# A change to a kernel

A Trainium2 kernel in Tile for eight cores. Each change is traced through the code before it is run; then its result is given, and at the end why.

## The inputs

From the reference program:

~~~python
kernel_name = 'mk_macaron_d1_jaxref_r8_08ded8'
~~~

The reference program's inputs, by name, type and shape, before any split over the cores:

~~~text
L0_attn_x: bfloat16 [8, 512, 256]
L0_attn_w_q: bfloat16 [256, 2048]
L0_attn_w_kv: bfloat16 [256, 1024]
L0_attn_w_dense: bfloat16 [2048, 256]
L0_ffn_sim_matrix: bfloat16 [256, 16]
L0_ffn_gates: bfloat16 [16]
L0_ffn_q_proj: bfloat16 [16, 256, 128]
L0_ffn_k_proj: bfloat16 [16, 256, 128]
L0_ffn_v_proj: bfloat16 [16, 256, 128]
L0_ffn_o_proj: bfloat16 [16, 128, 256]
~~~

## The kernel

This version passes the check below.

~~~python
from concourse import mybir, bass
from concourse.libnrt import PhysicalAddress, get_dma_mask_from_physical, logical_to_physical_core_id
F32 = mybir.dt.float32
BF = mybir.dt.bfloat16
FP16 = mybir.dt.float16
FR = mybir.dt.float32r
A = mybir.ActivationFunctionType
OP = mybir.AluOpType
AX = mybir.AxisListType
P = 128
T = 4
C = 256
E = 16
H = 128
S = 512
GROUPS = 4
HPG = 4
HEADS = 16
EPS = 1e-5
SCALE = 128.0 ** -0.5
NEG = -1.0e30
LN2 = 0.6931471805599453
def input_shard_spec():
    return {"L0_attn_x": (("core_a", "core_b", "hbm"), None, None)}
def kernel(tc, ins, outs):
    nc = tc.nc
    x_in = ins["L0_attn_x"]
    out = outs[0]
    with tc.sbuf_pool(name="const", bufs=1) as cp, tc.sbuf_pool(name="work", bufs=1) as wp, tc.sbuf_pool(name="rot", bufs=2) as rp, tc.psum_pool(name="ps", bufs=1) as pp, tc.tile_pool(name="dr", bufs=1, space=bass.MemoryType.DRAM) as dp:
        TAGS = {"U": 2, "B": 2, "C": 2, "D": 2}
        def ps(shape=(P, 512), dt=F32, name="ps", tag="C"):
            return pp.tile(list(shape), dt, name=name, tag=tag, bufs=TAGS[tag])
        x0 = cp.tile([P, T, C], BF, name="x0")
        nc.sync.dma_start(out=x0[:], in_=x_in[0].rearrange("(t p) c -> p t c", p=P))
        sim = cp.tile([P, 2, E], BF, name="sim")
        nc.scalar.dma_start(out=sim[:], in_=ins["L0_ffn_sim_matrix"][:, :].rearrange("(p t) e -> p t e", t=2))
        gat = cp.tile([P, E], BF, name="gat")
        nc.scalar.dma_start(out=gat[:], in_=ins["L0_ffn_gates"][:].partition_broadcast(P))
        W = cp.tile([P, 3, E, 2, H], BF, name="W")
        for c4 in range(4):
            for j, n in enumerate("qkv"):
                src = ins[f"L0_ffn_{n}_proj"][c4 * 4:(c4 + 1) * 4].rearrange("e (p t) h -> p e t h", t=2)
                nc.sync.dma_start(out=W[:, j, c4 * 4:(c4 + 1) * 4], in_=src)
        O = cp.tile([P, E, C], BF, name="O")
        nc.sync.dma_start(out=O[:], in_=ins["L0_ffn_o_proj"][:, :, :].rearrange("e h c -> h e c"))
        Wq = cp.tile([P, 2, HEADS * H], BF, name="Wq")
        nc.sync.dma_start(out=Wq[:], in_=ins["L0_attn_w_q"][:, :].rearrange("(p t) e -> p t e", t=2))
        Wkv = cp.tile([P, 2, 2 * GROUPS * H], BF, name="Wkv")
        nc.sync.dma_start(out=Wkv[:], in_=ins["L0_attn_w_kv"][:, :].rearrange("(p t) e -> p t e", t=2))
        Wd = cp.tile([P, HEADS, C], BF, name="Wd")
        nc.sync.dma_start(out=Wd[:], in_=ins["L0_attn_w_dense"][:, :].rearrange("(h d) c -> d h c", d=P))
        nc.scalar.preload_act_table_set("natural_log_exp_and_others")
        idf = cp.tile([P, P], F32, name="idf")
        nc.gpsimd.memset(idf[:], 0.0)
        nc.gpsimd.affine_select(idf[:], idf[:], pattern=[[1, P]], compare_op=OP.not_equal, fill=1.0, base=0, channel_multiplier=-1)
        idb = cp.tile([P, P], BF, name="idb")
        nc.gpsimd.tensor_copy(idb[:], idf[:])
        idh = cp.tile([P, P], FP16, name="idh")
        nc.gpsimd.tensor_copy(idh[:], idf[:])
        maskn = cp.tile([P, P], BF, name="maskn")
        nc.gpsimd.memset(maskn[:], 0.0)
        nc.gpsimd.affine_select(maskn[:], maskn[:], pattern=[[-1, P]], compare_op=OP.is_ge, fill=NEG, base=0, channel_multiplier=1)
        ones = cp.tile([P, P], F32, name="ones")
        nc.gpsimd.memset(ones[:], 1.0)
        oneb = cp.tile([P, 1], BF, name="oneb")
        nc.gpsimd.memset(oneb[:], 1.0)
        b10 = cp.tile([P, 1], F32, name="b10")
        nc.gpsimd.memset(b10[:], 10.0 * LN2)
        def bc_t(ap, n):
            return ap.unsqueeze(1).to_broadcast([P, n, E])
        def bc_e(ap, n):
            return ap.unsqueeze(2).to_broadcast([P, n, E])
        def ln_stats(src, nm, tiles):
            n = len(tiles)
            mv = wp.tile([P, n, 2], F32, name=f"mv_{nm}")
            for k, i in enumerate(tiles):
                st = rp.tile([P, 6], F32, name=f"st_{nm}", tag="bnst", bufs=4)
                nc.vector.bn_stats(st[:], src[:, i, :])
                nc.vector.bn_aggr(mv[:, k, :], st[:])
            vv = wp.tile([P, 2, n], F32, name=f"vv_{nm}")
            nc.vector.tensor_scalar(vv[:, 0, :], mv[:, :, 1], EPS, None, OP.add)
            rv = wp.tile([P, n], F32, name=f"rv_{nm}")
            nc.vector.reciprocal(rv[:], vv[:, 0, :])
            nc.vector.scalar_tensor_tensor(rv[:], mv[:, :, 1], float(C), rv[:], OP.mult, OP.mult)
            nc.vector.tensor_scalar(vv[:, 1, :], rv[:], 1e-24, float(2.0 ** 50), OP.max, OP.mult)
            ee = wp.tile([P, 2, n], F32, name=f"ee_{nm}")
            nc.scalar.activation(ee[:], vv[:], A.Ln)
            nc.scalar.activation(ee[:], ee[:], A.Exp, scale=-0.5)
            return mv, ee
        def route(raw, mv, ee, nm, first, n):
            rawv = raw.rearrange("p (t e) -> p t e", e=E)
            f = wp.tile([P, n], F32, name=f"f_{nm}")
            fi = wp.tile([P, n, E], F32, name=f"fi_{nm}")
            sg = wp.tile([P, n, E], F32, name=f"sg_{nm}")
            if first:
                nc.vector.scalar_tensor_tensor(f[:], ee[:, 1, :], float(2.0 ** 25), ee[:, 0, :], OP.mult, OP.mult)
            else:
                nc.vector.tensor_scalar(f[:], ee[:, 1, :], float(2.0 ** 25), None, OP.mult)
            nc.vector.tensor_tensor(fi[:], bc_t(isim[:], n), bc_e(f[:], n), OP.mult)
            if first:
                for i in range(n):
                    nc.vector.scalar_tensor_tensor(sg[:, i, :], simst[:, 1, :], mv[:, i, 0:1], fi[:, i, :], OP.mult, OP.mult)
                nc.vector.tensor_tensor(sg[:], sg[:], bc_t(sig[:], n), OP.add)
                sub = sg[:]
            else:
                sub = bc_t(sig[:], n)
            L = wp.tile([P, n, E], F32, name=f"L_{nm}")
            nc.vector.tensor_tensor(L[:], rawv, fi[:], OP.mult)
            nc.vector.tensor_tensor(L[:], L[:], sub, OP.subtract)
            mx = wp.tile([P, n], F32, name=f"mx_{nm}")
            nc.vector.tensor_reduce(mx[:], L[:], axis=AX.X, op=OP.max)
            mp = wp.tile([P, n], F32, name=f"mp_{nm}")
            nc.vector.tensor_scalar(mp[:], mx[:], 0.0, None, OP.max)
            G = wp.tile([P, n, E], F32, name=f"G_{nm}")
            nc.vector.scalar_tensor_tensor(G[:], L[:], 0.0, bc_e(mp[:], n), OP.max, OP.subtract)
            w = wp.tile([P, n, E], F32, name=f"w_{nm}")
            nc.scalar.activation(w[:], G[:], A.Exp)
            ina = wp.tile([P, n], F32, name=f"ina_{nm}")
            nc.vector.tensor_scalar(ina[:], mx[:], 0.0, None, OP.is_le)
            fb = wp.tile([P, n, E], F32, name=f"fb_{nm}")
            top = wp.tile([P, n, 8], F32, name=f"top_{nm}")
            for i in range(n):
                nc.vector.max(top[:, i, :], L[:, i, :])
            nc.vector.memset(top[:, :, 2:8], 3.0e38)
            for i in range(n):
                nc.vector.match_replace(fb[:, i, :], in_to_replace=top[:, i, :], in_values=L[:, i, :], imm_value=1.0e38)
            nc.vector.scalar_tensor_tensor(fb[:], fb[:], 1.0e38, bc_e(ina[:], n), OP.is_equal, OP.mult)
            M = wp.tile([P, n, E], F32, name=f"M_{nm}")
            nc.vector.scalar_tensor_tensor(M[:], L[:], 0.0, fb[:], OP.is_gt, OP.max)
            nc.vector.tensor_tensor(w[:], w[:], M[:], OP.mult)
            sm = wp.tile([P, n], F32, name=f"sm_{nm}")
            nc.vector.tensor_reduce(sm[:], w[:], axis=AX.X, op=OP.add)
            nc.vector.reciprocal(sm[:], sm[:])
            nc.vector.tensor_tensor(w[:], w[:], bc_e(sm[:], n), OP.mult)
            return w
        x0T = wp.tile([P, 2, S], BF, name="x0T")
        raw1 = []
        def x0_in(p):
            pt = ps((P, 2, 2, P), BF, name="x0T_ps")
            for u in range(2):
                for t in range(2):
                    nc.tensor.transpose(pt[:, t, u, :], x0[:, 2 * p + u, t::2], idb[:])
            nc.scalar.copy(x0T[:, :, p * 256:(p + 1) * 256], pt[:].rearrange("p t u k -> p t (u k)"))
            r = ps((P, 2, E), F32, name="raw1")
            for u in range(2):
                i = 2 * p + u
                for t in range(2):
                    nc.tensor.matmul(r[:, u, :], lhsT=x0T[:, t, i * P:(i + 1) * P], rhs=sim[:, t, :], start=(t == 0), stop=(t == 1))
            raw1.append(r)
        ET = mybir.EngineType
        ms = tc.manual_schedule(engines={ET.PE, ET.Activation, ET.DVE})
        ms.__enter__()
        simf = cp.tile([P, 2, 2, E], F32, name="simf")
        nc.vector.tensor_tensor(simf[:, :, 0, :], sim[:], sim[:], OP.mult)
        nc.vector.tensor_copy(simf[:, :, 1, :], sim[:])
        x0_in(0)
        st1 = [ln_stats(x0, "a0", (0, 1))]
        cs_ps = ps(name="cs_ps")
        for t in range(2):
            nc.tensor.matmul(cs_ps[:, 0:2 * E], lhsT=ones[:], rhs=simf[:, t].rearrange("p a e -> p (a e)"), start=(t == 0), stop=(t == 1))
        simst = cp.tile([P, 2, E], F32, name="simst")
        nc.vector.tensor_scalar(simst[:, 0, :], cs_ps[:, 0:E], 1e-24, None, OP.max)
        nc.vector.tensor_copy(simst[:, 1, :], cs_ps[:, E:2 * E])
        isim = cp.tile([P, E], F32, name="isim")
        nc.scalar.activation(isim[:], simst[:, 0, :], A.Ln, scale=float(2.0 ** 20))
        nc.scalar.activation(isim[:], isim[:], A.Exp, scale=-0.5, bias=b10[:])
        sig = cp.tile([P, E], F32, name="sig")
        nc.vector.tensor_scalar(sig[:], gat[:], -1.0, 80.0, OP.mult, OP.min)
        nc.scalar.activation(sig[:], sig[:], A.Exp)
        nc.vector.tensor_scalar(sig[:], sig[:], 1.0, None, OP.add)
        nc.vector.reciprocal(sig[:], sig[:])
        wr1 = wp.tile([P, T, E], F32, name="wr1")
        wm1 = wp.tile([P, T, E], F32, name="wm1")
        wh1 = wp.tile([P, T, E], F32, name="wh1")
        def route1(p):
            mv, ee = st1[p]
            w1 = route(raw1[p][:].rearrange("p t e -> p (t e)"), mv, ee, f"a{p}", True, 2)
            sl = slice(2 * p, 2 * p + 2)
            nc.vector.tensor_tensor(wr1[:, sl], w1[:], bc_e(ee[:, 0, :], 2), OP.mult)
            return lambda: (
                nc.vector.scalar_tensor_tensor(wm1[:, sl], wr1[:, sl], -1.0, bc_e(mv[:, :, 0], 2), OP.mult, OP.mult),
                nc.vector.tensor_scalar(wh1[:, sl], w1[:], 0.5, None, OP.mult))
        later = [route1(0)]
        x0_in(1)
        ms.__exit__(None, None, None)
        f1 = wp.tile([P, 4096], F32, name="f1", tag="sh")
        acc = f1[:, 0:1536].rearrange("p (t c) -> p t c", t=T)
        accP = f1[:, 1536:3072].rearrange("p (t c) -> p t c", t=T)
        x1P = f1[:, 3072:4096].rearrange("p (t c) -> p t c", t=T)
        pool_first = [True] * T
        def qkv_unit(i, e, first):
            pt = ps((P, 3, H), F32, name="P_ps", tag="U" if (e + i // 2) % 2 else "B")
            for t in range(2):
                nc.tensor.matmul(pt[:], lhsT=x0T[:, t, i * P:(i + 1) * P], rhs=W[:, :, e, t, :], start=(t == 0), stop=(t == 1))
            pf = pt[:].rearrange("p j h -> p (j h)")
            ws = wr1[:, i, e:e + 1]
            if e % 3 == 1 or e == 15:
                if pool_first[i]:
                    nc.scalar.activation(accP[:, i, :], pf, A.Copy, scale=ws)
                    pool_first[i] = False
                else:
                    tmp = rp.tile([P, 3 * H], F32, name="tmpP", tag="tmpP", bufs=4)
                    nc.scalar.activation(tmp[:], pf, A.Copy, scale=ws)
                    nc.gpsimd.tensor_tensor(accP[:, i, :], accP[:, i, :], tmp[:], OP.add)
            elif first:
                nc.vector.tensor_scalar(acc[:, i, :], pf, ws, None, OP.mult)
            else:
                nc.vector.scalar_tensor_tensor(acc[:, i, :], pf, ws, acc[:, i, :], OP.mult, OP.add)
        qT1 = wp.tile([P, S], F32, name="qT1")
        kT1 = wp.tile([P, S], F32, name="kT1")
        def qkv_finish(i):
            cp_ = ps((P, 3 * H), F32, name="corr_ps")
            nc.tensor.matmul(cp_[:], lhsT=wmT[:, i * P:(i + 1) * P], rhs=cswT[:], start=True, stop=True)
            nc.vector.tensor_tensor(acc[:, i, :], cp_[:], acc[:, i, :], OP.add)
            nc.vector.tensor_tensor(acc[:, i, :], accP[:, i, :], acc[:, i, :], OP.add)
            tp = ps((P, 2, P), F32, name="qkT_ps")
            for j in range(2):
                nc.tensor.transpose(tp[:, j, :], acc[:, i, j * H:(j + 1) * H], idf[:])
            nc.scalar.copy(qT1[:, i * P:(i + 1) * P], tp[:, 0, :])
            nc.scalar.copy(kT1[:, i * P:(i + 1) * P], tp[:, 1, :])
        def softmax_rows(sc, L, pdst, nm, norm=True):
            mx = rp.tile([P, 1], F32, name=f"smx_{nm}", tag="smx", bufs=8)
            nc.vector.tensor_reduce(mx[:], sc[:, 0:L], axis=AX.X, op=OP.max)
            nc.vector.tensor_scalar(mx[:], mx[:], -SCALE, None, OP.mult)
            sm = rp.tile([P, 1], F32, name=f"ssm_{nm}", tag="ssm", bufs=8)
            nc.scalar.activation(pdst, sc[:, 0:L], A.Exp, bias=mx[:], scale=SCALE, accum_out=sm[:])
            nc.vector.reciprocal(sm[:], sm[:])
            if norm:
                nc.vector.tensor_scalar(pdst, pdst, sm[:], None, OP.mult)
            return sm
        aoTh = wp.tile([P, S], BF, name="aoTh")
        aoTl = wp.tile([P, S], BF, name="aoTl")
        def ffn1_attn(i):
            L = (i + 1) * P
            sc = ps(name="sc1")
            if i:
                nc.tensor.matmul(sc[:, 0:i * P], lhsT=qT1[:, i * P:(i + 1) * P], rhs=kT1[:, 0:i * P], start=True, stop=True)
            nc.tensor.matmul(sc[:, i * P:L], lhsT=qT1[:, i * P:(i + 1) * P], rhs=kT1[:, i * P:L], start=True, stop=False)
            nc.tensor.matmul(sc[:, i * P:L], lhsT=idb[:], rhs=maskn[:], start=False, stop=True)
            pr = rp.tile([P, S], F32, name="pr1", tag="pr1", bufs=2)
            rs = softmax_rows(sc, L, pr[:, 0:L], "f1", norm=False)
            nc.vector.tensor_scalar(wh1[:, i, :], wh1[:, i, :], rs[:], None, OP.mult)
            ptp = ps((P, T, P), F32, name="PT1_ps")
            for j in range(i + 1):
                nc.tensor.transpose(ptp[:, j, :], pr[:, j * P:(j + 1) * P], idf[:])
            pts = rp.tile([P, T, P], F32, name="PT1", tag="PT1", bufs=2)
            nc.scalar.copy(pts[:, 0:i + 1, :], ptp[:, 0:i + 1, :])
            ao = ps((P, P), F32, name="ao1")
            for j in range(i + 1):
                nc.tensor.matmul(ao[:], lhsT=acc[:, j, 2 * H:3 * H], rhs=pts[:, j, :], start=(j == 0), stop=(j == i))
            nc.scalar.copy(aoTh[:, i * P:(i + 1) * P], ao[:])
            nc.vector.tensor_tensor(aoTl[:, i * P:(i + 1) * P], ao[:], aoTh[:, i * P:(i + 1) * P], OP.subtract)
        x1 = wp.tile([P, T, C], F32, name="x1")
        def ffn1_o(i):
            firstP = True
            first = True
            for e2 in range(E // 2):
                pt = ps((P, 2, C), F32, name="o1_ps", tag="U")
                rhs = O[:, 2 * e2:2 * e2 + 2, :]
                nc.tensor.matmul(pt[:], lhsT=aoTh[:, i * P:(i + 1) * P], rhs=rhs, start=True, stop=False)
                nc.tensor.matmul(pt[:], lhsT=aoTl[:, i * P:(i + 1) * P], rhs=rhs, start=False, stop=True)
                for u in range(2):
                    e = 2 * e2 + u
                    ws = wh1[:, i, e:e + 1]
                    if e2 % 3 == 1:
                        if firstP:
                            nc.scalar.activation(x1P[:, i, :], pt[:, u, :], A.Copy, scale=ws)
                            firstP = False
                        else:
                            tmp = rp.tile([P, C], F32, name="tmpO", tag="tmpP", bufs=4)
                            nc.scalar.activation(tmp[:], pt[:, u, :], A.Copy, scale=ws)
                            nc.gpsimd.tensor_tensor(x1P[:, i, :], x1P[:, i, :], tmp[:], OP.add)
                    elif first:
                        nc.vector.scalar_tensor_tensor(x1[:, i, :], pt[:, u, :], ws, x0[:, i, :], OP.mult, OP.add)
                        first = False
                    else:
                        nc.vector.scalar_tensor_tensor(x1[:, i, :], pt[:, u, :], ws, x1[:, i, :], OP.mult, OP.add)
                yield
            nc.vector.tensor_tensor(x1[:, i, :], x1[:, i, :], x1P[:, i, :], OP.add)
        def g_qkv(p):
            for e in range(E):
                for i in (2 * p, 2 * p + 1):
                    qkv_unit(i, e, e == 0)
                    yield
        def g_chain(p):
            wm_in(p)
            for i in (2 * p, 2 * p + 1):
                qkv_finish(i)
                yield
            for i in (2 * p, 2 * p + 1):
                ffn1_attn(i)
                yield
        def g_o(p):
            for i in (2 * p, 2 * p + 1):
                yield from ffn1_o(i)
        def run(*gens):
            lists = [(g, n) for g, n in gens]
            total = max(n for _, n in lists)
            done = [0] * len(lists)
            for k in range(total):
                for q, (g, n) in enumerate(lists):
                    while done[q] * total < (k + 1) * n:
                        done[q] += 1
                        next(g, None)
            for g, _ in lists:
                for _ in g:
                    pass
        def seq(*gens):
            for g in gens:
                yield from g
        q0 = g_qkv(0)
        for _ in range(8):
            next(q0)
        st1.append(ln_stats(x0, "a1", (2, 3)))
        later.append(route1(1))
        for f in later:
            f()
        run((q0, 24))
        wmT = wp.tile([E, S], FR, name="wmT")
        csw_ps = ps(name="csw_ps")
        for e in range(E):
            for j in range(3):
                for t in range(2):
                    nc.tensor.matmul(csw_ps[:, j * E + e:j * E + e + 1], lhsT=W[:, j, e, t, :], rhs=oneb[:], start=(t == 0), stop=(t == 1))
        csw = wp.tile([P, 3 * E], F32, name="csw")
        nc.scalar.copy(csw[:], csw_ps[:, 0:3 * E])
        cswT_ps = ps((E, 3 * H), F32, name="cswT_ps")
        for j in range(3):
            nc.tensor.transpose(cswT_ps[:, j * H:(j + 1) * H], csw[:, j * E:(j + 1) * E], idf[:])
        cswT = wp.tile([E, 3 * H], FR, name="cswT")
        nc.scalar.copy(cswT[:], cswT_ps[:])
        def wm_in(p):
            wmT_ps = ps((E, 2, P), F32, name="wmT_ps")
            for u in range(2):
                nc.tensor.transpose(wmT_ps[:, u, :], wm1[:, 2 * p + u, :], idf[:])
            nc.scalar.copy(wmT[:, p * 256:(p + 1) * 256], wmT_ps[:].rearrange("p u k -> p (u k)"))
        run((g_chain(0), 4))
        run((g_qkv(1), 32))
        xnT = wp.tile([P, 2, S], FP16, name="xnT")
        kT = wp.tile([P, GROUPS, S], FP16, name="kT")
        V = wp.tile([P, T, GROUPS, H + 1], FP16, name="V")
        nc.gpsimd.memset(V[:, :, :, H:H + 1], 1.0)
        ctxT = wp.tile([P, HEADS, S], FP16, name="ctxT")
        x2 = wp.tile([P, T, C], F32, name="x2")
        rsall = wp.tile([P, T, HEADS], F32, name="rsall")
        def attn_in(p, tag):
            tl = (2 * p, 2 * p + 1)
            mv2, ee2 = ln_stats(x1, f"b{p}", tl)
            pt = ps((P, 2, 2, P), FP16, name="xnT_ps", tag=tag)
            for u, i in enumerate(tl):
                xn = rp.tile([P, C], FP16, name="xn2", tag="xn2", bufs=2)
                nc.vector.tensor_scalar(xn[:], x1[:, i, :], mv2[:, u, 0:1], ee2[:, 0, u:u + 1], OP.subtract, OP.mult)
                for t in range(2):
                    nc.tensor.transpose(pt[:, t, u, :], xn[:, t::2], idh[:])
            sl = slice(p * 256, (p + 1) * 256)
            nc.scalar.copy(xnT[:, :, sl], pt[:].rearrange("p t u k -> p t (u k)"))
            for g2 in range(GROUPS // 2):
                pt = ps((P, 2, 256), F32, name="k_ps", tag=tag)
                for u in range(2):
                    g = 2 * g2 + u
                    for t in range(2):
                        nc.tensor.matmul(pt[:, u, :], lhsT=Wkv[:, t, g * H:(g + 1) * H], rhs=xnT[:, t, sl], start=(t == 0), stop=(t == 1))
                nc.scalar.copy(kT[:, 2 * g2:2 * g2 + 2, sl], pt[:])
            for i in tl:
                pt = ps((P, GROUPS, H), F32, name="v_ps", tag=tag)
                for t in range(2):
                    nc.tensor.matmul(pt[:], lhsT=xnT[:, t, i * P:(i + 1) * P], rhs=Wkv[:, t, GROUPS * H:2 * GROUPS * H], start=(t == 0), stop=(t == 1))
                nc.vector.tensor_copy(V[:, i, :, 0:H], pt[:])
        class Heads:
            def __init__(self, p, h0):
                self.p, self.h0, self.g = p, h0, h0 // HPG
                self.sl = slice(p * 256, (p + 1) * 256)
            def q(self):
                qp = ps((P, 2, 256), F32, name="q_ps", tag="D")
                for u in range(2):
                    h = self.h0 + u
                    for t in range(2):
                        nc.tensor.matmul(qp[:, u, :], lhsT=Wq[:, t, h * H:(h + 1) * H], rhs=xnT[:, t, self.sl], start=(t == 0), stop=(t == 1))
                self.qh = rp.tile([P, 2, 256], FP16, name="qh", tag="qh", bufs=3)
                if self.p == 0:
                    nc.scalar.copy(self.qh[:], qp[:])
                else:
                    nc.vector.tensor_copy(self.qh[:], qp[:])
            def scores(self):
                nj = 2 * self.p + 2
                self.PT = PT = rp.tile([P, 4, 2, 256], FP16, name="PT", tag="PT", bufs=3)
                for j in range(nj):
                    sc = ps((P, 2, 256), F32, name="sc", tag="B")
                    q0 = 0 if j < nj - 1 else P
                    for u in range(2):
                        nc.tensor.matmul(sc[:, u, q0:], lhsT=kT[:, self.g, j * P:(j + 1) * P], rhs=self.qh[:, u, q0:], start=True, stop=True)
                    nc.scalar.activation(PT[:, j, :, q0:], sc[:, :, q0:], A.Exp, scale=SCALE)
                    if j >= nj - 2:
                        nc.gpsimd.affine_select(PT[:, j, :, q0:q0 + P], PT[:, j, :, q0:q0 + P], pattern=[[0, 2], [1, P]], compare_op=OP.is_ge, fill=0.0, base=0, channel_multiplier=-1)
            def av(self):
                h0 = self.h0
                self.ctx = rp.tile([P, 2, 2, H], FP16, name="ctx", tag="ctx", bufs=4)
                for u2 in range(2):
                    i = 2 * self.p + u2
                    av = ps((P, 2, H + 1), F32, name="av_ps", tag="C")
                    for u in range(2):
                        for j in range(i + 1):
                            nc.tensor.matmul(av[:, u, :], lhsT=self.PT[:, j, u, u2 * P:(u2 + 1) * P], rhs=V[:, j, self.g, :], start=(j == 0), stop=(j == i))
                    rs = rsall[:, i, h0:h0 + 2]
                    nc.vector.reciprocal(rs, av[:, :, H])
                    nc.vector.tensor_tensor(self.ctx[:, u2, :, :], av[:, :, 0:H], rs.unsqueeze(2).to_broadcast([P, 2, H]), OP.mult)
            def out(self):
                tp = ps((P, 2, 2, P), FP16, name="ctxT_ps", tag="D")
                for u2 in range(2):
                    for u in range(2):
                        nc.tensor.transpose(tp[:, u, u2, :], self.ctx[:, u2, u, :], idh[:])
                dst = ctxT[:, self.h0:self.h0 + 2, self.sl]
                src = tp[:].rearrange("p u a k -> p u (a k)")
                if self.p == 0:
                    nc.scalar.copy(dst, src)
                else:
                    nc.vector.tensor_copy(dst, src)
        def g_heads(p):
            hs = [Heads(p, h0) for h0 in range(0, HEADS, 2)]
            n = len(hs)
            for k in range(n + 3):
                if k < n:
                    hs[k].q()
                if 0 <= k - 1 < n:
                    hs[k - 1].scores()
                if 0 <= k - 2 < n:
                    hs[k - 2].av()
                if 0 <= k - 3 < n:
                    hs[k - 3].out()
                yield
        def dense(i):
            pt = ps((P, C), F32, name="d_ps", tag="U")
            for h in range(HEADS):
                nc.tensor.matmul(pt[:], lhsT=ctxT[:, h, i * P:(i + 1) * P], rhs=Wd[:, h, :], start=(h == 0), stop=(h == HEADS - 1))
            nc.vector.tensor_tensor(x2[:, i, :], pt[:], x1[:, i, :], OP.add)
        xhT = wp.tile([P, 2, S], FP16, name="xhT")
        xlT = wp.tile([P, 2, S], FP16, name="xlT")
        wT = wp.tile([E, 2, 256], FP16, name="wT")
        wbc = [wp.tile([P, E, 256], FP16, name=f"wbc{p}") for p in range(2)]
        wdr = [dp.tile([E, 256], FP16, name=f"wdr{p}") for p in range(2)]
        def ffn2_route(p):
            tl = (2 * p, 2 * p + 1)
            mv3, ee3 = ln_stats(x2, f"c{p}", tl)
            raw3 = ps((P, 2, E), F32, name="raw3", tag="U")
            pts = [ps((P, 2, 2, P), FP16, name="xhT_ps", tag="U"), ps((P, 2, 2, P), FP16, name="xlT_ps", tag="U")]
            sl = slice(p * 256, (p + 1) * 256)
            for u, i in enumerate(tl):
                xf = rp.tile([P, C], F32, name="xf3", tag="xf3", bufs=2)
                nc.vector.tensor_scalar(xf[:], x2[:, i, :], mv3[:, u, 0:1], ee3[:, 0, u:u + 1], OP.subtract, OP.mult)
                xh = rp.tile([P, C], FP16, name="xh3", tag="xh3", bufs=2)
                nc.scalar.copy(xh[:], xf[:])
                xl = rp.tile([P, C], FP16, name="xl3", tag="xl3", bufs=2)
                nc.vector.tensor_tensor(xl[:], xf[:], xh[:], OP.subtract)
                for t in range(2):
                    nc.tensor.transpose(pts[0][:, t, u, :], xh[:, t::2], idh[:])
                    nc.tensor.transpose(pts[1][:, t, u, :], xl[:, t::2], idh[:])
            nc.scalar.copy(xhT[:, :, sl], pts[0][:].rearrange("p t u k -> p t (u k)"))
            nc.vector.tensor_copy(xlT[:, :, sl], pts[1][:].rearrange("p t u k -> p t (u k)"))
            for u, i in enumerate(tl):
                n = 0
                for src in (xhT, xlT):
                    for t in range(2):
                        nc.tensor.matmul(raw3[:, u, :], lhsT=src[:, t, i * P:(i + 1) * P], rhs=sim[:, t, :], start=(n == 0), stop=(n == 3))
                        n += 1
            w3 = route(raw3[:].rearrange("p t e -> p (t e)"), mv3, ee3, f"c{p}", False, 2)
            wT_ps = ps((E, 256), F32, name="wT_ps", tag="U")
            for u in range(2):
                nc.tensor.transpose(wT_ps[:, u * P:(u + 1) * P], w3[:, u, :], idf[:])
            nc.vector.tensor_copy(wT[:, p, :], wT_ps[:])
            nc.scalar.dma_start(out=wdr[p][:], in_=wT[:, p, :])
            nc.scalar.dma_start(out=wbc[p][:], in_=wdr[p][:].partition_broadcast(P))
        qT3 = wp.tile([P, S], FR, name="qT3")
        kT3 = wp.tile([P, S], FR, name="kT3")
        V3 = wp.tile([P, T, H], FP16, name="V3")
        def x_tile(p, e):
            X = rp.tile([P, 2, 256], FP16, name="X3", tag="X3", bufs=4)
            x_fill(X, p, e)
            return X
        def x_fill(X, p, e):
            nc.vector.tensor_tensor(X[:], xhT[:, :, p * 256:(p + 1) * 256], wbc[p][:, e, :].unsqueeze(1).to_broadcast([P, 2, 256]), OP.mult)
        def ffn2_qkv(p, pre=()):
            sl = slice(p * 256, (p + 1) * 256)
            qk = ps((P, 2, 256), F32, name="qk3_ps", tag="B" if p == 0 else "D")
            vp = ps((P, 2, H), F32, name="v3_ps", tag="B" if p == 0 else "D")
            for e in range(E):
                X = pre[e] if e < len(pre) else x_tile(p, e)
                for t in range(2):
                    st, sp = (e == 0 and t == 0), (e == E - 1 and t == 1)
                    for j in range(2):
                        nc.tensor.matmul(qk[:, j, :], lhsT=W[:, j, e, t, :], rhs=X[:, t, :], start=st and j == 0, stop=sp, skip_group_check=True)
                    for u in range(2):
                        nc.tensor.matmul(vp[:, u, :], lhsT=X[:, t, u * P:(u + 1) * P], rhs=W[:, 2, e, t, :], start=st and u == 0, stop=sp, skip_group_check=True)
                yield
            nc.scalar.copy(qT3[:, sl], qk[:, 0, :])
            nc.vector.tensor_copy(kT3[:, sl], qk[:, 1, :])
            nc.scalar.copy(V3[:, 2 * p:2 * p + 2, :], vp[:])
        xo = wp.tile([P, T, C], BF, name="xo")
        every = wp.tile([P, T, 7, C], BF, name="every", tag="sh")
        def ffn2_out(i):
            p, u = i // 2, i % 2
            L = (i + 1) * P
            sc = ps(name="sc3")
            if i:
                nc.tensor.matmul(sc[:, 0:i * P], lhsT=qT3[:, i * P:(i + 1) * P], rhs=kT3[:, 0:i * P], start=True, stop=True)
            nc.tensor.matmul(sc[:, i * P:L], lhsT=qT3[:, i * P:(i + 1) * P], rhs=kT3[:, i * P:L], start=True, stop=False)
            nc.tensor.matmul(sc[:, i * P:L], lhsT=idb[:], rhs=maskn[:], start=False, stop=True)
            pr = rp.tile([P, S], FP16, name="pr3", tag="pr3", bufs=2)
            rs = softmax_rows(sc, L, pr[:, 0:L], "f3", norm=False)
            nc.vector.tensor_scalar(rs[:], rs[:], 0.5, None, OP.mult)
            yield
            ptp = ps((P, T, P), FP16, name="PT3_ps")
            for j in range(i + 1):
                nc.tensor.transpose(ptp[:, j, :], pr[:, j * P:(j + 1) * P], idh[:])
            pts = rp.tile([P, T, P], FP16, name="PT3", tag="PT3", bufs=2)
            nc.scalar.copy(pts[:, 0:i + 1, :], ptp[:, 0:i + 1, :])
            ao = ps((P, P), F32, name="ao3")
            for j in range(i + 1):
                nc.tensor.matmul(ao[:], lhsT=V3[:, j, :], rhs=pts[:, j, :], start=(j == 0), stop=(j == i))
            aoT = rp.tile([P, P], FP16, name="aoT3", tag="aoT3", bufs=2)
            nc.scalar.copy(aoT[:], ao[:])
            yield
            op_ = ps((P, C), F32, name="o3_ps", tag="U")
            for q4 in range(4):
                wa = rp.tile([P, 4, P], FP16, name="wa3", tag="wa3", bufs=4)
                nc.vector.tensor_tensor(wa[:], aoT[:].unsqueeze(1).to_broadcast([P, 4, P]), wbc[p][:, 4 * q4:4 * q4 + 4, u * P:(u + 1) * P], OP.mult)
                for k in range(4):
                    e = 4 * q4 + k
                    nc.tensor.matmul(op_[:], lhsT=wa[:, k, :], rhs=O[:, e, :], start=(e == 0), stop=(e == E - 1))
            nc.vector.scalar_tensor_tensor(xo[:, i, :], op_[:], rs[:], x2[:, i, :], OP.mult, OP.add)
        def exact_attention():
            for h in range(HEADS):
                g = h // HPG
                pt = ps(name="qx_ps")
                for t in range(2):
                    nc.tensor.matmul(pt[:], lhsT=Wq[:, t, h * H:(h + 1) * H], rhs=xnT[:, t, :], start=(t == 0), stop=(t == 1))
                qh = rp.tile([P, 2, 256], FP16, name="qhx", tag="qh", bufs=3)
                qv = qh[:].rearrange("p a b -> p (a b)")
                nc.scalar.copy(qv, pt[:])
                for i in range(T):
                    L = (i + 1) * P
                    sc = ps(name="scx")
                    if i:
                        nc.tensor.matmul(sc[:, 0:i * P], lhsT=qv[:, i * P:(i + 1) * P], rhs=kT[:, g, 0:i * P], start=True, stop=True)
                    nc.tensor.matmul(sc[:, i * P:L], lhsT=qv[:, i * P:(i + 1) * P], rhs=kT[:, g, i * P:L], start=True, stop=False)
                    nc.tensor.matmul(sc[:, i * P:L], lhsT=idb[:], rhs=maskn[:], start=False, stop=True)
                    pr = rp.tile([P, S], FP16, name="prx", tag="pr3", bufs=2)
                    softmax_rows(sc, L, pr[:, 0:L], "x")
                    tp = ps((P, T, P), FP16, name="PTx_ps")
                    for j in range(i + 1):
                        nc.tensor.transpose(tp[:, j, :], pr[:, j * P:(j + 1) * P], idh[:])
                    pts = rp.tile([P, T, P], FP16, name="PTx", tag="PT3", bufs=2)
                    nc.scalar.copy(pts[:, 0:i + 1, :], tp[:, 0:i + 1, :])
                    ct = ps((P, P), F32, name="ctx_psx")
                    for j in range(i + 1):
                        nc.tensor.matmul(ct[:], lhsT=V[:, j, g, 0:H], rhs=pts[:, j, :], start=(j == 0), stop=(j == i))
                    nc.vector.tensor_copy(ctxT[:, h, i * P:(i + 1) * P], ct[:])
            for i in range(T):
                dense(i)
            ffn2_route(0)
            for e, X in enumerate(pre):
                x_fill(X, 0, e)
        def range_flag():
            a1 = wp.tile([P, T * HEADS], F32, name="rng1")
            rv = rsall[:].rearrange("p t h -> p (t h)")
            nc.vector.tensor_scalar(a1[:], rv, 0.0, None, OP.is_gt)
            nc.vector.scalar_tensor_tensor(a1[:], rv, 256.0, a1[:], OP.is_le, OP.mult)
            a2 = wp.tile([P, 1], F32, name="rng2")
            nc.vector.tensor_reduce(a2[:], a1[:], axis=AX.X, op=OP.min)
            fp = ps((1, 1), F32, name="rng_ps")
            nc.tensor.matmul(fp[:], lhsT=a2[:], rhs=ones[:, 0:1], start=True, stop=True)
            fi = wp.tile([1, 1], mybir.dt.int32, name="rng")
            nc.vector.tensor_copy(fi[:], fp[:])
            return nc.values_load(fi[0:1, 0:1], engines=[ET.PE, ET.Activation, ET.DVE, ET.SP], min_val=0, max_val=P)
        run((g_chain(1), 4))
        run((g_o(0), 16))
        attn_in(0, "D")
        run((g_o(1), 16))
        run((g_heads(0), 11))
        attn_in(1, "U")
        dense(0)
        dense(1)
        g1 = g_heads(1)
        next(g1)
        next(g1)
        ffn2_route(0)
        for _ in range(7):
            next(g1)
        run((g1, 2))
        pre = [x_tile(0, e) for e in range(4)]
        with tc.block():
            tc.mark_branch_hint_location("range_ok", 0, engines=[ET.PE, ET.Activation, ET.DVE])
            good = range_flag()
            dense(2)
        with tc.If(good < P, preferred_fallthrough_block=True, label="range_ok"):
            exact_attention()
        dense(3)
        ffn2_route(1)
        run((ffn2_qkv(0, pre), 16))
        run((ffn2_qkv(1), 16), (seq(ffn2_out(0), ffn2_out(1)), 4))
        run((ffn2_out(2), 3), (ffn2_out(3), 3))
        with tc.collective(replica_groups=[list(range(8))], shared_outs=[every[:]], sems=T) as cc:
            recv = cc.sems
            for arm in tc.SwitchCoreId([ET.Pool, ET.SP], n=128):
                r = arm.logical % 8
                root = arm.logical - r
                if r == 0:
                    cc.wait_entry_barrier(synchronizes=[every[:]])
                    masks = [get_dma_mask_from_physical(logical_to_physical_core_id(root + k), logical_to_physical_core_id(root)) for k in range(1, 8)]
                    total = sum(bin(m).count("1") for m in masks)
                    for i in range(T):
                        nc.sync.dma_start(out=out[0, i * P:(i + 1) * P, :], in_=xo[:, i, :])
                        cc.wait_inc(recv[i], total, acquire=[every[:, i]])
                        nc.sync.dma_start(out=out[1:8, i * P:(i + 1) * P, :].rearrange("b p c -> p b c"), in_=every[:, i])
                else:
                    src = logical_to_physical_core_id(arm.logical)
                    dst = logical_to_physical_core_id(root)
                    pa = PhysicalAddress.from_phys(dst, node_id=arm.node_id_4)
                    for i in range(T):
                        cc.remote_dma(every[:, i, r - 1, :], xo[:, i, :], remote_sem=recv[i], pid=pa.pnc, routing_id=pa.rid, dma_engine_mask=get_dma_mask_from_physical(src, dst))
~~~

## The check

Each version is built for the chip and then run in the instruction-level simulator with its race detector on. The run must end, and the outputs must be finite and agree with the reference within bounds. A version can fail by a data race, a semaphore race, a deadlock, NaN or inf, wrong values, a read of memory that it has not written, or a refusal by the build. The simulator fills memory that was never written with NaN and refuses most reads of bytes that still belong to an earlier tile. Tile gives a tile its slot at its first write; tiles of one tag take their slots in the order in which the code first writes them, while other ready work may be reordered; a deadlock over slots is found when the kernel is built.

## Change 1, to the kernel above

~~~diff
--- before.py
+++ after.py
@@ -428,11 +428,15 @@
                 if 0 <= k - 3 < n:
                     hs[k - 3].out()
                 yield
-        def dense(i):
+        def dense_mm(i):
             pt = ps((P, C), F32, name="d_ps", tag="U")
             for h in range(HEADS):
                 nc.tensor.matmul(pt[:], lhsT=ctxT[:, h, i * P:(i + 1) * P], rhs=Wd[:, h, :], start=(h == 0), stop=(h == HEADS - 1))
+            return pt
+        def dense_add(i, pt):
             nc.vector.tensor_tensor(x2[:, i, :], pt[:], x1[:, i, :], OP.add)
+        def dense(i):
+            dense_add(i, dense_mm(i))
         xhT = wp.tile([P, 2, S], FP16, name="xhT")
         xlT = wp.tile([P, 2, S], FP16, name="xlT")
         wT = wp.tile([E, 2, 256], FP16, name="wT")
@@ -559,17 +563,19 @@
             ffn2_route(0)
             for e, X in enumerate(pre):
                 x_fill(X, 0, e)
-        def range_flag():
-            a1 = wp.tile([P, T * HEADS], F32, name="rng1")
+        a1 = wp.tile([P, T * HEADS], F32, name="rng1")
+        a2 = wp.tile([P, 1], F32, name="rng2")
+        fi = wp.tile([1, 1], mybir.dt.int32, name="rng")
+        def range_rows():
             rv = rsall[:].rearrange("p t h -> p (t h)")
             nc.vector.tensor_scalar(a1[:], rv, 0.0, None, OP.is_gt)
             nc.vector.scalar_tensor_tensor(a1[:], rv, 256.0, a1[:], OP.is_le, OP.mult)
-            a2 = wp.tile([P, 1], F32, name="rng2")
             nc.vector.tensor_reduce(a2[:], a1[:], axis=AX.X, op=OP.min)
+        def range_count():
             fp = ps((1, 1), F32, name="rng_ps")
             nc.tensor.matmul(fp[:], lhsT=a2[:], rhs=ones[:, 0:1], start=True, stop=True)
-            fi = wp.tile([1, 1], mybir.dt.int32, name="rng")
             nc.vector.tensor_copy(fi[:], fp[:])
+        def range_load():
             return nc.values_load(fi[0:1, 0:1], engines=[ET.PE, ET.Activation, ET.DVE, ET.SP], min_val=0, max_val=P)
         run((g_chain(1), 4))
         run((g_o(0), 16))
@@ -586,13 +592,17 @@
         for _ in range(7):
             next(g1)
         run((g1, 2))
-        pre = [x_tile(0, e) for e in range(4)]
-        with tc.block():
+        with tc.block(), tc.manual_schedule(engines={ET.PE, ET.DVE}):
             tc.mark_branch_hint_location("range_ok", 0, engines=[ET.PE, ET.Activation, ET.DVE])
-            good = range_flag()
-            dense(2)
+            range_rows()
+            pre = [x_tile(0, 0)]
+            range_count()
+            pre += [x_tile(0, e) for e in range(1, 4)]
+            d2 = dense_mm(2)
+            good = range_load()
         with tc.If(good < P, preferred_fallthrough_block=True, label="range_ok"):
             exact_attention()
+        dense_add(2, d2)
         dense(3)
         ffn2_route(1)
         run((ffn2_qkv(0, pre), 16))
~~~

### Trace

1. The hunks, in order.
 - `dense` splits into `dense_mm` (16 matmuls into a `d_ps` tile, tag U, 2 buffers) and `dense_add` (DVE write of `x2[:, i, :]`).
 - `range_flag` splits into `range_rows`, `range_count` and `range_load`; `a1`, `a2` and `fi` become tiles made at kernel scope.
 - The list `pre` (tag X3, 4 buffers) moves inside the block. The block gains `tc.manual_schedule(engines={ET.PE, ET.DVE})`. The flag load goes after the matmuls of `dense_mm(2)`, and `dense_add(2, d2)` goes after the If.

2. Names. `range_rows` and `range_count` read `a1`, `a2` and `fi` as closures, bound just above them. `route` has its own local `fi`, so no clash arises there. `exact_attention` reads `pre`, which is bound in the kernel by `pre = [x_tile(0, 0)]` and extended to four entries by `pre += [...]` before the If. `ffn2_qkv(0, pre)` uses indices 0 to 3 from the list and makes 4 to 15 itself. This closes.

3. First writes. `a1` is written by `is_gt` over `rsall` before `scalar_tensor_tensor` reads it. `a2` is written by `tensor_reduce` in `range_rows` and then read as `lhsT=a2[:]`. `fi` is written by `tensor_copy(fi[:], fp[:])` and then read by `values_load`. All of `rsall` (4 by 16 columns) is written by the `av` calls: p=0 gives i=0 and 1, p=1 gives i=2 and 3, with h0 = 0 to 14. `run((g1, 2))` drains the generator first. An early `tile()` call takes no slot, because the slot comes at the first write.

4. Can the fixed orders of PE and DVE wait on each other in a ring?
 - DVE: rows, X of expert 0, copy of `fp` to `fi`, X of experts 1 to 3, then its flag load.
 - PE: `rng_ps` matmul, 16 dense matmuls, then its flag load.
 - The PE matmul waits for `a2`, which DVE has already issued. The DVE copy waits for that matmul, which is first on PE. X of expert 0 waits for `wbc[0]`, loaded by the scalar-queue DMA traced in the earlier `ffn2_route(0)`, which needs nothing from this block. The loads come last and wait on the copy.
 There is no ring. `rng_ps` takes a C slot, and the last C users before it are `av_ps` tiles whose DVE reads precede the block.

5. `dense_mm(2)` operands. `ctxT[:, h, 256:384]` for 16 heads is written by `out()` of the p=1 heads, on DVE, all traced before the block. The output is `[P, 256]` fp32, 1 KiB, inside one bank. Start is at h=0 and stop at h=15, so the bank accumulates alone. The two U slots were last held by the `ffn2_route(0)` tiles, ending with `wT_ps`, which is read by `nc.vector.tensor_copy(wT[:, p, :], wT_ps[:])` before the block. `d2` gets a slot.

6. Does holding `d2` across the If starve tag U inside it? The reader of `d2` is `dense_add(2, d2)`, after the If, so one of two U slots stays taken throughout `exact_attention`. The If body is built whether or not it is taken. Its 16-head loop uses `ps(name=...)` with the default tag C. The four `dense(i)` calls use U one at a time: `dense(0)` fills the free slot, its DVE add releases it, and so on to `dense(3)`. One slot is enough there.

7. The harder part is `ffn2_route(0)` in the If. Three tiles are requested, but `raw3` is first written only after both copies. Code order of the writes is `pts[0]` at u=0, t=0, then `pts[1]` at u=0, t=0. In literal PE order, `pts[1]` would need a second slot while `pts[0]` still awaits its u=1 transposes, and that would be a deadlock.

8. Is the PE order literal inside the If? Both manual schedules have ended: `ms.__exit__` ran long before, and the new `with` closes before `tc.If`. Scheduling inside the If is therefore the ordinary kind, where ready work may pass a blocked first write.
 - `pts[0]` takes the free slot. Its u=0 transposes need `xh` of u=0, and its u=1 transposes need `xh` of u=1. `xf3`, `xh3` and `xl3` each have 2 buffers for two trips, so u=1 needs no release by `pts[1]`.
 - The four `xh` transposes and the copy into `xhT` can run, freeing the slot. `pts[1]` then takes it, using the two waiting `xl` tiles. Its DVE copy into `xlT` frees the slot.
 - `raw3` takes it next and is released by the `L` multiply in `route`. `wT_ps` comes last and is released by its copy.
 The first-write order `pts[0]`, `pts[1]`, `raw3`, `wT_ps` is kept with one slot. The ring closes only if the scheduler does not let the u=1 `xh` transposes pass the blocked `xl` transpose, so a residual risk of D remains.

9. Values when the If is taken. `exact_attention` calls `dense(2)` with recomputed `ctxT`; `dense_add(2, d2)` then overwrites `x2[:, 2, :]` with the sum from the older `ctxT`. That spoils the fallback for tile 2. Is the branch taken in the check? It needs some reciprocal row sum that is not positive or exceeds 256, that is, an overflowing sum or a sum of exponentials below 1/256. The drawn inputs are not printed. The label and `preferred_fallthrough_block=True` mark the fast route as normal, so this is a possible fault, not a shown one.

10. Values when it is not taken. `d2` holds the same 16-term sum as before and `dense_add` adds the same `x1`. `x2[:, 2]` has its next readers in `ffn2_route(1)`, traced after `dense_add(2, d2)` and `dense(3)`. `dense(3)` takes the second U slot, or the first one after the add. With `d2` released by the DVE add, the later `ffn2_route(1)` has both slots.

11. Ordering across the branch. The DVE read of `d2` after PE matmuls is a tracked dependence on a tile, so Tile supplies the wait. In the If, DVE writes `x2[:, 2]` and the later `dense_add` is on the same tracked tile. `d2` owns its bank, since PSUM tiles are padded to a bank, so no other writer reaches it. Under the PSUM page of the Trainium skill, PE and DVE touching one bank and quadrant at once would collide; the dependence of the add on the last matmul keeps them apart.

12. X3 slots. Four tiles, four buffers, all live until `ffn2_qkv(0, pre)`. `x_fill` in the If rewrites the same tiles and needs no new slot. The fifth X waits for the matmuls of the first, which come before it in the list. This closes.

13. Weighing. The riskiest new access is the PSUM tile `d2` held over the If; `nc.scalar.copy(xhT[:, :, sl], pts[0]...)` lets the remaining U slot be recycled under free scheduling. Ranked after it is the stale overwrite in a branch that the check probably does not take. The forecast is a pass, with a slot deadlock at the build as the main alternative.

Verdict before the run: it passes the check (chance of passing: 60 in 100).

### Result

The version deadlocked.

~~~text
concourse.bass_interp.DeadlockException: Deadlock detected!
Tile d_ps_3541 (needed by I-2068, BassTileConditionalBlock from kernel.py::603) is waiting for a slot of tag 'U' of pool 'ps' (bufs=2); only 1 of that tag's slots is held (by d_ps_2037), but this control-flow block can't start until as many are free as its body uses.
If the tiles on a line above must be live at the same time, raise bufs= for their tag or give some of them another tag.
Core 0, ins I-3705, InstTensorTensor from kernel.py::437 deadlocked waiting for instruction I-3594, InstTensorTensor from kernel.py::437 to complete in instruction I-3705
Core 0, ins I-3707, InstMatmult from kernel.py::434 deadlocked waiting for instruction I-2160, InstTensorCopy from kernel.py::560 to complete in instruction I-3707
Core 0, ins I-3707, InstMatmult from kernel.py::434 deadlocked waiting for instruction I-3696, InstMatmult from kernel.py::472 to start in instruction I-3707
Core 0, ins I-3708, InstMatmult from kernel.py::434 deadlocked waiting for instruction I-2252, InstTensorCopy from kernel.py::560 to complete in instruction I-3708
Core 0, ins I-3708, InstMatmult from kernel.py::434 deadlocked waiting for instruction I-3696, InstMatmult from kernel.py::472 to start in instruction I-3708
Core 0, ins I-3708, InstMatmult from kernel.py::434 deadlocked waiting for instruction I-3707, InstMatmult from kernel.py::434 to start in instruction I-3708
Core 0, ins I-3709, InstMatmult from kernel.py::434 deadlocked waiting for instruction I-3708, InstMatmult from kernel.py::434 to start in instruction I-3709
Core 0, ins I-3710, InstMatmult from kernel.py::434 deadlocked waiting for instruction I-2436, In
~~~

## Trying a fix

The message says that the conditional block I-2068 cannot start until as many slots of tag `U` are free as its body uses. One of the two is held by `d_ps_2037`, the tile `d2`. Its last reader, `dense_add(2, d2)`, stands after the `If` and writes `x2[:, 2, :]`, which the `dense(2)` in `exact_attention` also writes. So I-3705, likely that add, waits for I-3594 on the same line, likely inside the body, while the body waits for the slot that the add would free. The moved add set this off; the list is cut at I-2436. A repair must read `d2` before the `If`. Another tag would free the slot but still let the old sum overwrite a taken branch's tile, the fault step 9 names. Adding after `range_load()` mends both.

~~~diff
--- before.py
+++ after.py
@@ -601,7 +601,7 @@
             d2 = dense_mm(2)
             good = range_load()
+            dense_add(2, d2)
         with tc.If(good < P, preferred_fallthrough_block=True, label="range_ok"):
             exact_attention()
-        dense_add(2, d2)
         dense(3)
         ffn2_route(1)
~~~

Both `U` slots can be free when the `If` starts, as in the kernel that passes, and a taken branch now overwrites the older sum. In the fixed DVE order the add comes last and waits only for the 16 dense matmuls, which stand before the PE load and need nothing later from DVE, so no ring forms. What remains is a second fault hidden so far, such as the four X3 tiles first written inside the block; that weighs little. Chance of passing: 88 in 100.

The patched version passed the check.

The run confirms that reading `d2` before the `If` removes the deadlock. It does not show the value repair, since nothing printed says that the branch is taken, and no chip ran it. The patch cures the fault. It gives up the part of the change that put the add behind the branch. "A repair must read `d2` before the `If`" is too wide: for the slot alone the text itself names another tag.

## Why change 1 failed

The rule that decides the case comes from the message: a control-flow block starts only when as many slots of a tag are free as its body uses, where none of the body's own tiles holds one already. The add that would free the slot of `d2` also writes `x2[:, 2, :]` after the body's `dense(2)` has written it, so it must wait for the body, and neither can go first. Before the change, `dense(2)` did its matmuls and its add inside the block ahead of the `If`, so no U slot was held across it, and a taken branch wrote its own sum last.

On a chip. The build stops while the instructions are being ordered, so no program exists and nothing reaches a chip.

The trace in hindsight. Step 6 asked the right question and answered it wrongly. It said "One slot is enough there", counting U tiles one at a time as though the body of the If could begin with one slot free and recycle it. Step 8 built on this by letting `pts[0]`, `pts[1]`, `raw3` and `wT_ps` share one slot in turn. Neither step checked when a control-flow block takes its slots.

The printed code had the warning: `"U": 2`, a tile written before `tc.If` and read only after it, and a body full of U tiles. Step 7 had already found that `ffn2_route(0)` needs a second slot in literal order.

Step 13 named the right tile and the right kind of failure, but ranked it as the main alternative to a pass. Its clause that the remaining U slot can "be recycled under free scheduling" repeats the error of step 8: the body does not start with one slot, so nothing in it is there to be rescheduled.

Step 9 named a second fault rightly: `dense_add(2, d2)` overwriting the recomputed tile after `exact_attention`. By the order of the code the patched version mends it as well, though whether the check takes that branch is not printed.

To carry over. When a change carries a pool tile across a `tc.If`, compare the slots of its tag left free before the block with those the block's body uses beyond the ones its own tiles already hold, because the block waits for that many at its start. If too few are free, a reader that must itself wait for the body, as this add does through `x2[:, 2, :]`, cannot release the tile in time.
